# A change to a kernel

A Trainium2 kernel in raw Bass. Each change is traced through the code before it is run; then its result is given, and at the end why.

## The inputs

The reference program's inputs, by name, type and shape:

~~~text
r_dense_features: float32 [512, 128]
ids: int32 [512, 26]
tbl_0: float32 [1000, 128]
tbl_1: float32 [12500, 128]
tbl_2: float32 [1250, 128]
tbl_3: float32 [1000, 128]
tbl_4: float32 [1000, 128]
tbl_5: float32 [1000, 128]
tbl_6: float32 [125000, 128]
tbl_7: float32 [1000, 128]
tbl_8: float32 [1250, 128]
tbl_9: float32 [12500, 128]
tbl_10: float32 [1250, 128]
tbl_11: float32 [1000, 128]
tbl_12: float32 [12500, 128]
tbl_13: float32 [12500, 128]
tbl_14: float32 [12500, 128]
tbl_15: float32 [1000, 128]
tbl_16: float32 [12500, 128]
tbl_17: float32 [1000, 128]
tbl_18: float32 [1000, 128]
tbl_19: float32 [1000, 128]
tbl_20: float32 [12500, 128]
tbl_21: float32 [1000, 128]
tbl_22: float32 [1250, 128]
tbl_23: float32 [1250, 128]
tbl_24: float32 [1250, 128]
tbl_25: float32 [1250, 128]
W_top1: float32 [607, 512]
b_top1: float32 [512]
W_top2: float32 [512, 256]
b_top2: float32 [256]
W_top3: float32 [256, 1]
~~~

## The kernel

This version passes the check below.

~~~python
from contextlib import ExitStack
import concourse.bass as bass
from concourse import mybir
BATCH = 512
FEATURES = 26
DIM = 128
TILE = 128
TILES = BATCH // TILE
HIDDEN1 = 512
HIDDEN2 = 256
SLOT_PITCH = 32
ONEHOT_TABLES = [0, 3, 4, 5, 7, 11, 15]
ONEHOT_ROWS = 1000
ACT_CHUNKS = 1
SLOTS = FEATURES + 1
GATHERED_TABLES = [f for f in range(FEATURES) if f not in ONEHOT_TABLES]
N_ONEHOT = len(ONEHOT_TABLES)
N_GATHERED = len(GATHERED_TABLES)
DENSE_SLOT = N_ONEHOT
FIRST_GATHERED_SLOT = N_ONEHOT + 1
SLOT_FEATURE = ONEHOT_TABLES + [FEATURES] + GATHERED_TABLES
COLUMNS = SLOTS - 1
PAIR_CHUNKS = -(-COLUMNS // 4)
FOLDED_CHUNKS = [2, 4, 5, 6]
FOLDED_WEIGHTS = {2: PAIR_CHUNKS, 4: 4, 5: 5, 6: PAIR_CHUNKS + 1}
WEIGHT_CHUNKS = PAIR_CHUNKS + 2
def place_of(f, k):
    if k < 8:
        return 64 + 16 * (k % 4) + 2 * f + k // 4, PAIR_CHUNKS - 1
    if k < 16:
        return 32 * (k % 4) + 2 * f + k // 4 - 2, 2
    return 32 * (k % 4) + f, k // 4
def dlrm_tower(nc, gather_ids, onehot_ids, onehot_biases, tables, dense_t, w_pairs, w_dense_a, w_dense_b,
               b1, w2, b2, w3, identity, out):
    F32, I32 = mybir.dt.float32, mybir.dt.int32
    F16, F32R = mybir.dt.float16, mybir.dt.float32r
    ALU, ACT = mybir.AluOpType, mybir.ActivationFunctionType
    ROW_CHUNKS = -(-ONEHOT_ROWS // 128)
    DVE_CHUNKS = ROW_CHUNKS - ACT_CHUNKS
    LAST_ROWS = ONEHOT_ROWS - 128 * (ROW_CHUNKS - 1)
    UPPER_BITS = -(1 << 12)
    BATCH_T = 4
    BATCHES = -(-N_GATHERED // BATCH_T)
    BATCH_SIZE = [min(BATCH_T, N_GATHERED - BATCH_T * b) for b in range(BATCHES)]
    GROUP = 4
    DOT_ROWS = (GROUP - 1) * SLOT_PITCH + COLUMNS
    PHASE = 8
    PHASES = TILE // GROUP // PHASE
    FOLDED_TILES = TILES - 2
    WARMING = 56
    CHUNKS1 = HIDDEN1 // 128
    CHUNKS2 = HIDDEN2 // 128
    BANK_BLOCKS = CHUNKS1 - 1
    ctx = ExitStack()
    with ctx:
        def sb(name, shape, dt=F32):
            return ctx.enter_context(nc.sbuf_tensor(name, shape, dt))
        def pb(name, shape):
            return ctx.enter_context(nc.psum_tensor(name, shape, F32))
        def sem(name):
            return ctx.enter_context(nc.semaphore(name))
        gather_idx = sb("gather_idx", [128, TILES, N_GATHERED], I32)
        rows = sb("rows", [128, 2, N_GATHERED, DIM])
        embT = sb("embT", [128, BATCH, SLOT_PITCH])
        pairs = sb("pairs", [128, 2, PAIR_CHUNKS, TILE])
        ident = sb("ident", [128, 128])
        ids_i = sb("ids_i", [128, 2, BATCH], I32)
        ids_h = sb("ids_h", [128, 2, BATCH], F16)
        bias = sb("bias", [128, 2 + ACT_CHUNKS])
        distance = sb("distance", [128, BATCH], F16)
        zeros = sb("zeros", [128, 128], F16)
        table = sb("table", [128, 2, ROW_CHUNKS, DIM])
        masked = sb("masked", [128, 2, ROW_CHUNKS, DIM], I32)
        high = sb("high", [128, 2, ROW_CHUNKS, DIM], F32R)
        low = sb("low", [128, 2, ROW_CHUNKS, DIM], F32R)
        onehot = sb("onehot", [128, 2, ROW_CHUNKS, BATCH], F32R)
        denseT = sb("denseT", [128, BATCH])
        wp = sb("wp", [128, WEIGHT_CHUNKS, HIDDEN1])
        wda = sb("wda", [128, HIDDEN1])
        wdb = sb("wdb", [128, HIDDEN1])
        w2s = sb("w2s", [128, CHUNKS1, HIDDEN2])
        w3s = sb("w3s", [128, CHUNKS2])
        b1s = sb("b1s", [128, CHUNKS1])
        b2s = sb("b2s", [128, CHUNKS2])
        h1 = sb("h1", [128, CHUNKS1, TILE])
        h2 = sb("h2", [128, CHUNKS2, TILE])
        y = sb("y", [1, BATCH])
        turned = [pb(f"turned{i}", [128, BATCH_T, TILE]) for i in range(2)]
        dots = [pb(f"dots{i}", [128, PHASE, 128]) for i in range(2)]
        mlp = [pb(f"mlp{i}", [128, 512]) for i in range(2)]
        selected = [dots[i][:, 0:4, :].rearrange("p a b -> p (a b)") for i in range(2)]
        spread = nc.dram_tensor("spread", (FOLDED_TILES, 2, 128, 2 * TILE), F32, kind="Internal").ap()
        gather_ids_loaded = sem("gather_ids_loaded")
        ident_loaded = sem("ident_loaded")
        bias_loaded = sem("bias_loaded")
        onehot_ids_loaded = [sem(f"onehot_ids_loaded{i}") for i in range(2)]
        table_loaded = [sem(f"table_loaded{i}") for i in range(2)]
        mlp_loaded = sem("mlp_loaded")
        dense_loaded = sem("dense_loaded")
        gathered = [[sem(f"gathered{i}_{b}") for b in range(BATCHES)] for i in range(2)]
        zeros_ready = sem("zeros_ready")
        pad_zeroed = sem("pad_zeroed")
        ids_relative = sem("ids_relative")
        high_ready = sem("high_ready")
        masked_ready = sem("masked_ready")
        low_ready = sem("low_ready")
        onehot_ready = [sem("onehot_ready_act"), sem("onehot_ready_dve")]
        distance_ready = sem("distance_ready")
        table_selected = sem("table_selected")
        table_placed = sem("table_placed")
        slots_ready = sem("slots_ready")
        weights_added = sem("weights_added")
        transposed = sem("transposed")
        batch_placed = [sem("batch_placed_act"), sem("batch_placed_dve")]
        pairs_zeroed = sem("pairs_zeroed")
        dots_done = sem("dots_done")
        dots_copied = [sem("dots_copied_act"), sem("dots_copied_dve")]
        spread_written = sem("spread_written")
        folded = [sem(f"folded{i}") for i in range(2)]
        layer1_done = sem("layer1_done")
        h1_ready = [sem("h1_ready_act"), sem("h1_ready_dve")]
        layer2_done = sem("layer2_done")
        h2_ready = [sem("h2_ready_act"), sem("h2_ready_dve")]
        layer3_done = sem("layer3_done")
        y_ready = sem("y_ready")
        stored = sem("stored")
        PROLOGUE = []
        for i in range(max(N_ONEHOT, BATCHES)):
            if i < N_ONEHOT:
                PROLOGUE.append(("table", 0, i))
            if i < BATCHES:
                PROLOGUE.append(("batch", 0, i))
        def steps(text):
            names = {"D": "dots", "B": "batch", "P": "layer1_dense", "L": "layer1", "M": "layer2", "Y": "layer3"}
            return [(names[w[0]], *map(int, w[1:].split("."))) for w in text.split()]
        STEPS = PROLOGUE + steps("""
            B1.0 B1.1 D0.0 D0.1 D0.2 D0.3 B1.2 B1.3 P0.0 B1.4
            D1.0 D1.1 B2.0 D1.2 D1.3 B2.1 L0.0 M0.0 B2.2 Y0.0 B2.3 P1.0 L1.0 B2.4
            D2.0 D2.1 D2.2 M1.0 D2.3 Y1.0 B3.0 P2.0 B3.1 B3.2 L2.0 B3.3 M2.0 B3.4 Y2.0
            D3.0 D3.1 D3.2 D3.3 P3.0 L3.0 M3.0 Y3.0""")
        def dots_no(t, i):
            return t * PHASES + i
        def batch_no(t, b):
            return t * BATCHES + b
        def batch_placer(n):
            return 0 if n < BATCHES else n % 2
        def placed_by(engine, n):
            return sum(batch_placer(b) == engine for b in range(n))
        MLP_LOADS = [(wda[:, :], w_dense_a), (wdb[:, :], w_dense_b), (b1s[:, :], b1), (b2s[:, :], b2),
                     (w3s[:, :], w3), (w2s[:, :, :], w2)]
        MLP_LOADS += [(wp[:, c, :], w_pairs[:, c, :]) for c in range(WEIGHT_CHUNKS)]
        MLP_LOADED = 16 * len(MLP_LOADS)
        FOLDS = 2
        block = ctx.enter_context(nc.Block())
        @block.sync
        def _(sp):
            def load_ids(i):
                sp.dma_start(ids_i[:, i % 2, :], onehot_ids[i:i + 1, :].broadcast_to([128, BATCH])
                             ).then_inc(onehot_ids_loaded[i % 2], 16)
            sp.dma_start(gather_idx[:, :, :], gather_ids).then_inc(gather_ids_loaded, 16)
            full = 128 * (ROW_CHUNKS - 1)
            for i in range(N_ONEHOT):
                if i >= 2:
                    sp.wait_ge(ids_relative, i - 1)
                if i >= 1:
                    load_ids(i)
                if i >= 2:
                    sp.wait_ge(low_ready, i - 1)
                sp.dma_start(table[:, i % 2, 0:ROW_CHUNKS - 1, :],
                             tables[ONEHOT_TABLES[i]][0:full, :].rearrange("(c p) d -> p c d", p=128)
                             ).then_inc(table_loaded[i % 2], 16)
                if i == 0:
                    sp.wait_ge(pad_zeroed, 1)
                sp.dma_start(table[0:LAST_ROWS, i % 2, ROW_CHUNKS - 1, :],
                             tables[ONEHOT_TABLES[i]][full:ONEHOT_ROWS, :]).then_inc(table_loaded[i % 2], 16)
                if i == 0:
                    load_ids(0)
                    sp.dma_start(bias[:, :], onehot_biases).then_inc(bias_loaded, 16)
                    sp.dma_start(ident[:, :], identity).then_inc(ident_loaded, 16)
                if i == 1:
                    sp.dma_start(denseT[:, :], dense_t).then_inc(dense_loaded, 16)
            for dst, src in MLP_LOADS:
                sp.dma_start(dst, src).then_inc(mlp_loaded, 16)
            for t in range(FOLDED_TILES):
                for engine in range(2):
                    sp.wait_ge(dots_copied[engine], dots_no(t + 1, 0))
                sp.dma_start(spread[t].rearrange("h p x -> p h x"),
                             pairs[:, t % 2, 0:4, :].rearrange("p (h c) s -> p h (c s)", h=2)
                             ).then_inc(spread_written, 16)
                sp.wait_ge(spread_written, 16 * (t + 1))
                sp.dma_start(pairs[64:128, t % 2, PAIR_CHUNKS - 1, :],
                             spread[t, 0].rearrange("(r i) (c s) -> r (i c) s", r=4, c=2)[:, 0:16, :]
                             ).then_inc(folded[t % 2], 16)
                sp.dma_start(pairs[:, t % 2, 2, :],
                             spread[t, 1].rearrange("(r i) (c s) -> r (i c) s", r=4, c=2)[:, 0:32, :]
                             ).then_inc(folded[t % 2], 16)
            sp.wait_ge(y_ready, TILES)
            sp.dma_start(out, y[0:1, :]).then_inc(stored, 16)
            sp.wait_ge(stored, 16)
        @block.gpsimd
        def _(pool):
            nc.gpsimd.memset(embT[:, :, SLOTS:SLOT_PITCH], 0.0).then_inc(slots_ready, 1)
            pool.wait_ge(gather_ids_loaded, 16)
            for t in range(TILES):
                for n in range(N_GATHERED):
                    b = n // BATCH_T
                    if t >= 2 and n % BATCH_T == 0:
                        pool.wait_ge(transposed, batch_no(t - 2, b) + 1)
                    pool.indirect_dma_start(
                        out=rows[:, t % 2, n, :], out_offset=None, in_=tables[GATHERED_TABLES[n]][:, :],
                        in_offset=bass.IndirectOffsetOnAxis(ap=gather_idx[:, t, n:n + 1], axis=0),
                    ).then_inc(gathered[t % 2][b], 16)
        def hidden(m):
            return mlp[m // BANK_BLOCKS][:, (m % BANK_BLOCKS) * TILE:(m % BANK_BLOCKS + 1) * TILE]
        def place_batch(eng, copy, engine, t, b):
            eng.wait_ge(transposed, batch_no(t, b) + 1)
            n, s = BATCH_SIZE[b], FIRST_GATHERED_SLOT + BATCH_T * b
            bank = turned[batch_no(t, b) % 2]
            copy(embT[:, t * TILE:(t + 1) * TILE, s:s + n].rearrange("p b s -> p s b"),
                 bank[:, 0:n, :]).then_inc(batch_placed[engine], 1)
        def copy_dots(eng, copy, engine, t, i):
            n = dots_no(t, i)
            eng.wait_ge(dots_done, n + 1)
            if n == 0:
                eng.wait_ge(pairs_zeroed, 1)
            if t >= 2 and i == 0:
                eng.wait_ge(layer1_done, 2 * (t - 1))
            for j in (2 * engine, 2 * engine + 1):
                height = 32 if j < GROUP - 1 else COLUMNS
                block_of_j = dots[n % 2][32 * j:32 * j + height, :, COLUMNS * j:COLUMNS * (j + 1)]
                for r in range(4):
                    chunks = -(-(COLUMNS - r) // 4)
                    s0 = i * PHASE * GROUP + j
                    last = copy(
                        pairs[32 * r:32 * r + height, t % 2, 0:chunks, s0:s0 + (PHASE - 1) * GROUP + 1:GROUP]
                        .rearrange("p c g -> p g c"),
                        block_of_j[:, :, r::4])
            last.then_inc(dots_copied[engine], 1)
        @block.scalar
        def _(act):
            def copy(dst, src):
                return nc.scalar.copy(dst, src)
            def relate_ids(i):
                act.wait_ge(onehot_ids_loaded[i % 2], 16 * (i // 2 + 1))
                if i >= 2:
                    act.wait_ge(onehot_ready[1], DVE_CHUNKS * (i - 1))
                nc.scalar.activation(ids_h[:, i % 2, :], ids_i[:, i % 2, :], ACT.Identity,
                                     bias=bias[:, 0:1]).then_inc(ids_relative, 1)
            def make_onehot(i):
                act.wait_ge(ids_relative, i + 1)
                if i >= 2:
                    act.wait_ge(table_selected, i - 1)
                for n in range(ACT_CHUNKS):
                    m = i * ACT_CHUNKS + n
                    if m >= 1:
                        act.wait_ge(onehot_ready[0], m)
                    nc.scalar.activation(distance[:, :], ids_h[:, i % 2, :], ACT.Abs,
                                         bias=bias[:, 2 + n:3 + n]).then_inc(distance_ready, 1)
                    act.wait_ge(distance_ready, m + 1)
                    nc.scalar.activation(onehot[:, i % 2, DVE_CHUNKS + n, :], distance[:, :], ACT.Relu,
                                         bias=bias[:, 1:2], scale=-1.0).then_inc(onehot_ready[0], 1)
            def split_high(i):
                act.wait_ge(masked_ready, i + 1)
                if i >= 2:
                    act.wait_ge(table_selected, i - 1)
                nc.scalar.copy(high[:, i % 2, :, :], masked[:, i % 2, :, :].bitcast(F32)).then_inc(high_ready, 1)
            def step(kind, t, i):
                if kind == "table":
                    act.wait_ge(table_selected, i + 1)
                    nc.scalar.copy(embT[:, :, i], selected[i % 2][:, :]).then_inc(table_placed, 1)
                elif kind == "batch" and batch_placer(batch_no(t, i)) == 0:
                    place_batch(act, copy, 0, t, i)
                elif kind == "dots":
                    copy_dots(act, copy, 0, t, i)
                elif kind == "layer1":
                    if t == 0:
                        act.wait_ge(mlp_loaded, MLP_LOADED)
                    act.wait_ge(layer1_done, 2 * t + 1)
                    for m in range(BANK_BLOCKS):
                        last = nc.scalar.activation(h1[:, m, :], hidden(m), ACT.Relu, bias=b1s[:, m:m + 1])
                    last.then_inc(h1_ready[0], 1)
                elif kind == "layer2":
                    act.wait_ge(layer2_done, CHUNKS2 * t + 1)
                    nc.scalar.activation(h2[:, 0, :], mlp[0][:, 0:TILE], ACT.Relu,
                                         bias=b2s[:, 0:1]).then_inc(h2_ready[0], 1)
            act.wait_ge(zeros_ready, 1)
            nc.scalar.activation(distance[:, 0:128], zeros[:, :], ACT.Identity)
            act.wait_ge(bias_loaded, 16)
            relate_ids(0)
            done = 0
            for i in range(N_ONEHOT):
                split_high(i)
                make_onehot(i)
                if i + 1 < N_ONEHOT:
                    relate_ids(i + 1)
                if i:
                    step(*PROLOGUE[done])
                    step(*PROLOGUE[done + 1])
                    done += 2
            for s in STEPS[done:]:
                step(*s)
        @block.vector
        def _(dve):
            def copy(dst, src):
                return nc.vector.tensor_copy(dst, src)
            def make_onehot(i):
                if i >= 2:
                    dve.wait_ge(table_selected, i - 1)
                dve.wait_ge(ids_relative, i + 1)
                for c in range(DVE_CHUNKS):
                    nc.vector.tensor_scalar(onehot[:, i % 2, c, :], ids_h[:, i % 2, :], float(128 * c),
                                            None, ALU.is_equal).then_inc(onehot_ready[1], 1)
            def mask_table(i):
                dve.wait_ge(table_loaded[i % 2], 32 * (i // 2 + 1))
                if i >= 2:
                    dve.wait_ge(high_ready, i - 1)
                nc.vector.tensor_scalar(masked[:, i % 2, :, :], table[:, i % 2, :, :].bitcast(I32), UPPER_BITS,
                                        None, ALU.bitwise_and).then_inc(masked_ready, 1)
            def split_low(i):
                dve.wait_ge(masked_ready, i + 1)
                if i >= 2:
                    dve.wait_ge(table_selected, i - 1)
                nc.vector.tensor_tensor(low[:, i % 2, :, :], table[:, i % 2, :, :],
                                        masked[:, i % 2, :, :].bitcast(F32), ALU.subtract).then_inc(low_ready, 1)
            def step(kind, t, i):
                if kind == "batch" and batch_placer(batch_no(t, i)) == 1:
                    place_batch(dve, copy, 1, t, i)
                elif kind == "dots":
                    copy_dots(dve, copy, 1, t, i)
                elif kind == "layer1":
                    if t == 0:
                        dve.wait_ge(mlp_loaded, MLP_LOADED)
                    dve.wait_ge(layer1_done, 2 * (t + 1))
                    for m in range(BANK_BLOCKS, CHUNKS1):
                        last = nc.vector.tensor_scalar(h1[:, m, :], hidden(m), b1s[:, m:m + 1], 0.0,
                                                       ALU.add, ALU.max)
                    last.then_inc(h1_ready[1], 1)
                elif kind == "layer2":
                    dve.wait_ge(layer2_done, CHUNKS2 * (t + 1))
                    nc.vector.tensor_scalar(h2[:, 1, :], mlp[1][:, 0:TILE], b2s[:, 1:2], 0.0,
                                            ALU.add, ALU.max).then_inc(h2_ready[1], 1)
                elif kind == "layer3":
                    dve.wait_ge(layer3_done, t + 1)
                    nc.vector.tensor_copy(y[0:1, t * TILE:(t + 1) * TILE], mlp[0][0:1, 3 * TILE:4 * TILE]
                                          ).then_inc(y_ready, 1)
            nc.vector.memset(zeros[:, :], 0.0).then_inc(zeros_ready, 1)
            nc.vector.memset(table[:, :, ROW_CHUNKS - 1, :], 0.0).then_inc(pad_zeroed, 1)
            nc.vector.memset(pairs[:, :, :, :], 0.0).then_inc(pairs_zeroed, 1)
            for i in range(N_ONEHOT):
                mask_table(i)
                split_low(i)
                make_onehot(i)
            dve.wait_ge(dense_loaded, 16)
            nc.vector.tensor_copy(embT[:, :, DENSE_SLOT], denseT[:, :]).then_inc(slots_ready, 1)
            dve.wait_ge(mlp_loaded, MLP_LOADED)
            nc.vector.tensor_tensor(wda[:, :], wda[:, :], wdb[:, :], ALU.add).then_inc(weights_added, 1)
            for s in STEPS:
                step(*s)
        @block.tensor
        def _(pe):
            def cols(m):
                return slice(128 * m, 128 * (m + 1))
            def step(kind, t, i):
                if kind == "table":
                    if i >= 2:
                        pe.wait_ge(table_placed, i - 1)
                    for c in range(ROW_CHUNKS):
                        if c < DVE_CHUNKS:
                            pe.wait_ge(onehot_ready[1], i * DVE_CHUNKS + c + 1)
                        else:
                            pe.wait_ge(onehot_ready[0], i * ACT_CHUNKS + c - DVE_CHUNKS + 1)
                        for part, ready in ((high, high_ready), (low, low_ready)):
                            if c == 0:
                                pe.wait_ge(ready, i + 1)
                            last = nc.tensor.matmul(selected[i % 2][:, :], part[:, i % 2, c, :], onehot[:, i % 2, c, :],
                                                    start=(part is high and c == 0),
                                                    stop=(part is low and c == ROW_CHUNKS - 1))
                    last.then_inc(table_selected, 1)
                elif kind == "batch":
                    n = batch_no(t, i)
                    if n == 0:
                        pe.wait_ge(ident_loaded, 16)
                    pe.wait_ge(gathered[t % 2][i], 16 * BATCH_SIZE[i] * (t // 2 + 1))
                    if n >= 2:
                        placer = batch_placer(n - 2)
                        pe.wait_ge(batch_placed[placer], placed_by(placer, n - 1))
                    for m in range(BATCH_SIZE[i]):
                        last = nc.tensor.transpose(turned[n % 2][:, m, :], rows[:, t % 2, BATCH_T * i + m, :],
                                                   ident[:, :])
                    last.then_inc(transposed, 1)
                elif kind == "dots":
                    n = dots_no(t, i)
                    if i == 0:
                        for engine in range(2):
                            pe.wait_ge(batch_placed[engine], placed_by(engine, batch_no(t + 1, 0)))
                    if n == 0:
                        pe.wait_ge(table_placed, N_ONEHOT)
                        pe.wait_ge(slots_ready, 2)
                    if n >= 2:
                        for engine in range(2):
                            pe.wait_ge(dots_copied[engine], n - 1)
                    for g in range(PHASE):
                        s = t * TILE + (i * PHASE + g) * GROUP
                        last = nc.tensor.matmul(dots[n % 2][0:DOT_ROWS, g, 0:GROUP * COLUMNS],
                                                embT[:, s:s + GROUP, :].rearrange("p s k -> p (s k)")[:, 0:DOT_ROWS],
                                                embT[:, s:s + GROUP, 1:SLOTS], start=True, stop=True)
                    last.then_inc(dots_done, 1)
                elif kind == "layer1_dense":
                    if t == 0:
                        pe.wait_ge(mlp_loaded, MLP_LOADED)
                        pe.wait_ge(weights_added, 1)
                    if t >= 1:
                        pe.wait_ge(y_ready, t)
                    for m in range(CHUNKS1):
                        nc.tensor.matmul(hidden(m), wda[:, cols(m)], denseT[:, t * TILE:(t + 1) * TILE],
                                         start=(m % BANK_BLOCKS == 0), stop=False, skip_group_check=True)
                elif kind == "layer1":
                    for engine in range(2):
                        pe.wait_ge(dots_copied[engine], dots_no(t + 1, 0))
                    if t < FOLDED_TILES:
                        pe.wait_ge(folded[t % 2], (t // 2 + 1) * FOLDS * 16)
                        chunks = [(FOLDED_WEIGHTS[c], c) for c in FOLDED_CHUNKS]
                    else:
                        chunks = [(c, c) for c in range(PAIR_CHUNKS)]
                    for m in range(CHUNKS1):
                        for w, c in chunks:
                            last = nc.tensor.matmul(hidden(m), wp[:, w, cols(m)], pairs[:, t % 2, c, :],
                                                    start=False, stop=(c == PAIR_CHUNKS - 1), skip_group_check=True)
                        if m >= BANK_BLOCKS - 1:
                            last.then_inc(layer1_done, 1)
                elif kind == "layer2":
                    pe.wait_ge(h1_ready[0], t + 1)
                    for m in range(CHUNKS2):
                        for c in range(CHUNKS1):
                            if m == 0 and c == BANK_BLOCKS:
                                pe.wait_ge(h1_ready[1], t + 1)
                            last = nc.tensor.matmul(mlp[m][:, 0:TILE], w2s[:, c, 128 * m:128 * (m + 1)],
                                                    h1[:, c, :], start=(c == 0), stop=(c == CHUNKS1 - 1))
                        last.then_inc(layer2_done, 1)
                elif kind == "layer3":
                    for c in range(CHUNKS2):
                        pe.wait_ge(h2_ready[c], t + 1)
                        last = nc.tensor.matmul(mlp[0][0:1, 3 * TILE:4 * TILE], w3s[:, c:c + 1], h2[:, c, :],
                                                start=(c == 0), stop=(c == CHUNKS2 - 1))
                    last.then_inc(layer3_done, 1)
            pe.wait_ge(zeros_ready, 1)
            for _ in range(WARMING):
                nc.tensor.matmul(mlp[0][:, 0:128], zeros[:, :], zeros[:, :], start=True, stop=True)
            for s in STEPS:
                step(*s)
def pair_row(a, b):
    a, b = min(a, b), max(a, b)
    if b == FEATURES:
        return DIM + a
    return DIM + FEATURES + a * (2 * FEATURES - a - 1) // 2 + b - a - 1
def kernel(**inputs):
    import numpy as np
    import concourse.bacc as bacc
    from concourse.bass_utils import run_bass_kernel_spmd
    ids = np.asarray(inputs["ids"])
    w1 = np.asarray(inputs["W_top1"])
    place = np.full((128, WEIGHT_CHUNKS), w1.shape[0])
    for k in range(COLUMNS):
        for f in range(k + 1):
            row = pair_row(SLOT_FEATURE[f], SLOT_FEATURE[k + 1])
            place[32 * (k % 4) + f, k // 4] = row
            partition, chunk = place_of(f, k)
            place[partition, FOLDED_WEIGHTS[chunk]] = row
    padded = np.concatenate([w1, np.zeros((1, HIDDEN1), w1.dtype)])
    arrays = {
        "gather_ids": ids[:, GATHERED_TABLES].reshape(TILES, TILE, N_GATHERED).transpose(1, 0, 2),
        "onehot_ids": ids[:, ONEHOT_TABLES].T,
        "onehot_biases": np.stack([-np.arange(128), np.ones(128)] + [
            np.full(128, -128 * (-(-ONEHOT_ROWS // 128) - ACT_CHUNKS + n)) for n in range(ACT_CHUNKS)
        ], axis=1).astype(np.float32),
        "dense_t": np.asarray(inputs["r_dense_features"]).T,
        "w_pairs": padded[place],
        "w_dense_a": w1[0:DIM],
        "w_dense_b": w1[w1.shape[0] - DIM:],
        "b1": np.asarray(inputs["b_top1"]).reshape(-1, 128).T,
        "w2": np.asarray(inputs["W_top2"]).reshape(-1, 128, HIDDEN2).transpose(1, 0, 2),
        "b2": np.asarray(inputs["b_top2"]).reshape(-1, 128).T,
        "w3": np.asarray(inputs["W_top3"]).reshape(-1, 128).T,
        "identity": np.eye(128, dtype=np.float32),
    }
    arrays |= {f"tbl_{f}": np.asarray(inputs[f"tbl_{f}"]) for f in range(FEATURES)}
    arrays = {n: np.ascontiguousarray(a) for n, a in arrays.items()}
    nc = bacc.Bacc("TRN2", target_bir_lowering=False, num_devices=1)
    aps = {n: nc.dram_tensor(n, a.shape, mybir.dt.from_np(a.dtype), kind="ExternalInput").ap()
           for n, a in arrays.items()}
    out = nc.dram_tensor("out", (1, BATCH), mybir.dt.float32, kind="ExternalOutput").ap()
    dlrm_tower(nc, aps["gather_ids"], aps["onehot_ids"], aps["onehot_biases"],
               [aps[f"tbl_{f}"] for f in range(FEATURES)], aps["dense_t"], aps["w_pairs"], aps["w_dense_a"],
               aps["w_dense_b"], aps["b1"], aps["w2"], aps["b2"], aps["w3"], aps["identity"], out)
    r = run_bass_kernel_spmd(nc, [arrays], core_ids=[0])
    return r.results[0]["out"].reshape(BATCH, 1)
~~~

## The check

Each version is built for the chip and then run in the instruction-level simulator with its race detector on. The run must end, and the outputs must be finite and agree with the reference within bounds. A version can fail by a data race, a semaphore race, a deadlock, NaN or inf, wrong values, a read of memory that it has not written, or a refusal by the build. The simulator fills memory that was never written with NaN and refuses most reads of bytes that still belong to an earlier tile.

## Change 1, to the kernel above

~~~diff
--- before.py
+++ after.py
@@ -46,7 +46,11 @@
     DOT_ROWS = (GROUP - 1) * SLOT_PITCH + COLUMNS
     PHASE = 8
     PHASES = TILE // GROUP // PHASE
-    FOLDED_TILES = TILES - 2
+    LATE_BATCHES = 2
+    LATE_COLUMN = FIRST_GATHERED_SLOT + BATCH_T * (BATCHES - LATE_BATCHES) - 1
+    EARLY_CHUNKS = LATE_COLUMN // 4
+    ALL_DOTS = TILES * PHASES + PHASES // 2
+    FOLDED_TILES = TILES - 1
     WARMING = 56
     CHUNKS1 = HIDDEN1 // 128
     CHUNKS2 = HIDDEN2 // 128
@@ -135,11 +139,19 @@
             return [(names[w[0]], *map(int, w[1:].split("."))) for w in text.split()]
         STEPS = PROLOGUE + steps("""
             B1.0 B1.1 D0.0 D0.1 D0.2 D0.3 B1.2 B1.3 P0.0 B1.4
-            D1.0 D1.1 B2.0 D1.2 D1.3 B2.1 L0.0 M0.0 B2.2 Y0.0 B2.3 P1.0 L1.0 B2.4
-            D2.0 D2.1 D2.2 M1.0 D2.3 Y1.0 B3.0 P2.0 B3.1 B3.2 L2.0 B3.3 M2.0 B3.4 Y2.0
-            D3.0 D3.1 D3.2 D3.3 P3.0 L3.0 M3.0 Y3.0""")
+            D1.0 D1.1 B2.0 D1.2 D1.3 B2.1 L0.0 M0.0 B2.2 Y0.0 B2.3 P1.0 B2.4
+            D2.0 D2.1 D2.2 B3.0 D2.3 L1.0 M1.0 B3.1 Y1.0 P2.0 B3.2
+            D3.0 D3.1 D3.2 D3.3 L2.0 B3.3 M2.0 B3.4 Y2.0 D3.4 D3.5 P3.0 L3.0 L3.1 M3.0 Y3.0""")
         def dots_no(t, i):
             return t * PHASES + i
+        def dots_step(t, i):
+            if t < TILES - 1:
+                return PHASE * i, PHASE, 0, COLUMNS
+            if i < PHASES:
+                return PHASE * i, PHASE, 0, LATE_COLUMN
+            return 2 * PHASE * (i - PHASES), 2 * PHASE, LATE_COLUMN, COLUMNS - LATE_COLUMN
+        def dots_block(n, groups):
+            return dots[n % 2].rearrange("p a b -> p (a b)").rearrange("p (g c) -> p g c", g=groups)
         def batch_no(t, b):
             return t * BATCHES + b
         def batch_placer(n):
@@ -220,6 +232,7 @@
                  bank[:, 0:n, :]).then_inc(batch_placed[engine], 1)
         def copy_dots(eng, copy, engine, t, i):
             n = dots_no(t, i)
+            group, groups, column, columns = dots_step(t, i)
             eng.wait_ge(dots_done, n + 1)
             if n == 0:
                 eng.wait_ge(pairs_zeroed, 1)
@@ -227,14 +240,15 @@
                 eng.wait_ge(layer1_done, 2 * (t - 1))
             for j in (2 * engine, 2 * engine + 1):
                 height = 32 if j < GROUP - 1 else COLUMNS
-                block_of_j = dots[n % 2][32 * j:32 * j + height, :, COLUMNS * j:COLUMNS * (j + 1)]
+                block_of_j = dots_block(n, groups)[32 * j:32 * j + height, :, columns * j:columns * (j + 1)]
                 for r in range(4):
-                    chunks = -(-(COLUMNS - r) // 4)
-                    s0 = i * PHASE * GROUP + j
+                    first = column + (r - column) % 4
+                    count = -(-(column + columns - first) // 4)
+                    s0 = group * GROUP + j
                     last = copy(
-                        pairs[32 * r:32 * r + height, t % 2, 0:chunks, s0:s0 + (PHASE - 1) * GROUP + 1:GROUP]
-                        .rearrange("p c g -> p g c"),
-                        block_of_j[:, :, r::4])
+                        pairs[32 * r:32 * r + height, t % 2, first // 4:first // 4 + count,
+                              s0:s0 + (groups - 1) * GROUP + 1:GROUP].rearrange("p c g -> p g c"),
+                        block_of_j[:, :, first - column::4])
             last.then_inc(dots_copied[engine], 1)
         @block.scalar
         def _(act):
@@ -272,7 +286,7 @@
                     place_batch(act, copy, 0, t, i)
                 elif kind == "dots":
                     copy_dots(act, copy, 0, t, i)
-                elif kind == "layer1":
+                elif kind == "layer1" and (t < TILES - 1 or i == 1):
                     if t == 0:
                         act.wait_ge(mlp_loaded, MLP_LOADED)
                     act.wait_ge(layer1_done, 2 * t + 1)
@@ -327,7 +341,7 @@
                     place_batch(dve, copy, 1, t, i)
                 elif kind == "dots":
                     copy_dots(dve, copy, 1, t, i)
-                elif kind == "layer1":
+                elif kind == "layer1" and (t < TILES - 1 or i == 1):
                     if t == 0:
                         dve.wait_ge(mlp_loaded, MLP_LOADED)
                     dve.wait_ge(layer1_done, 2 * (t + 1))
@@ -346,6 +360,7 @@
             nc.vector.memset(zeros[:, :], 0.0).then_inc(zeros_ready, 1)
             nc.vector.memset(table[:, :, ROW_CHUNKS - 1, :], 0.0).then_inc(pad_zeroed, 1)
             nc.vector.memset(pairs[:, :, :, :], 0.0).then_inc(pairs_zeroed, 1)
+            nc.vector.memset(embT[:, (TILES - 1) * TILE:, LATE_COLUMN + 1:SLOTS], 0.0).then_inc(slots_ready, 1)
             for i in range(N_ONEHOT):
                 mask_table(i)
                 split_low(i)
@@ -390,20 +405,23 @@
                     last.then_inc(transposed, 1)
                 elif kind == "dots":
                     n = dots_no(t, i)
-                    if i == 0:
+                    group, groups, column, columns = dots_step(t, i)
+                    if i == 0 or i == PHASES:
+                        late = LATE_BATCHES if t == TILES - 1 and i == 0 else 0
                         for engine in range(2):
-                            pe.wait_ge(batch_placed[engine], placed_by(engine, batch_no(t + 1, 0)))
+                            pe.wait_ge(batch_placed[engine], placed_by(engine, batch_no(t + 1, 0) - late))
                     if n == 0:
                         pe.wait_ge(table_placed, N_ONEHOT)
-                        pe.wait_ge(slots_ready, 2)
+                        pe.wait_ge(slots_ready, 3)
                     if n >= 2:
                         for engine in range(2):
                             pe.wait_ge(dots_copied[engine], n - 1)
-                    for g in range(PHASE):
-                        s = t * TILE + (i * PHASE + g) * GROUP
-                        last = nc.tensor.matmul(dots[n % 2][0:DOT_ROWS, g, 0:GROUP * COLUMNS],
+                    for g in range(groups):
+                        s = t * TILE + (group + g) * GROUP
+                        last = nc.tensor.matmul(dots_block(n, groups)[0:DOT_ROWS, g, 0:GROUP * columns],
                                                 embT[:, s:s + GROUP, :].rearrange("p s k -> p (s k)")[:, 0:DOT_ROWS],
-                                                embT[:, s:s + GROUP, 1:SLOTS], start=True, stop=True)
+                                                embT[:, s:s + GROUP, 1 + column:1 + column + columns],
+                                                start=True, stop=True)
                     last.then_inc(dots_done, 1)
                 elif kind == "layer1_dense":
                     if t == 0:
@@ -415,18 +433,23 @@
                         nc.tensor.matmul(hidden(m), wda[:, cols(m)], denseT[:, t * TILE:(t + 1) * TILE],
                                          start=(m % BANK_BLOCKS == 0), stop=False, skip_group_check=True)
                 elif kind == "layer1":
-                    for engine in range(2):
-                        pe.wait_ge(dots_copied[engine], dots_no(t + 1, 0))
+                    early = t == TILES - 1 and i == 0
+                    copied = dots_no(t + 1, 0)
                     if t < FOLDED_TILES:
                         pe.wait_ge(folded[t % 2], (t // 2 + 1) * FOLDS * 16)
                         chunks = [(FOLDED_WEIGHTS[c], c) for c in FOLDED_CHUNKS]
+                    elif early:
+                        chunks = [(c, c) for c in range(EARLY_CHUNKS)]
                     else:
-                        chunks = [(c, c) for c in range(PAIR_CHUNKS)]
+                        copied = ALL_DOTS
+                        chunks = [(c, c) for c in range(EARLY_CHUNKS, PAIR_CHUNKS)]
+                    for engine in range(2):
+                        pe.wait_ge(dots_copied[engine], copied)
                     for m in range(CHUNKS1):
                         for w, c in chunks:
                             last = nc.tensor.matmul(hidden(m), wp[:, w, cols(m)], pairs[:, t % 2, c, :],
                                                     start=False, stop=(c == PAIR_CHUNKS - 1), skip_group_check=True)
-                        if m >= BANK_BLOCKS - 1:
+                        if m >= BANK_BLOCKS - 1 and not early:
                             last.then_inc(layer1_done, 1)
                 elif kind == "layer2":
                     pe.wait_ge(h1_ready[0], t + 1)
~~~

### Trace

1. Hunks in order.
   - Constants: `LATE_BATCHES`, `LATE_COLUMN`, `EARLY_CHUNKS` and `ALL_DOTS` are added, and `FOLDED_TILES` goes from 2 to 3, which resizes `spread` and lengthens the sync loop.
   - `STEPS`: tile 3's batches 3 and 4 move behind D3.0-D3.3, D3.4, D3.5 and L3.1 are new, and L1.0, L2.0, M and Y move.
   - Helpers: `dots_step` and `dots_block` are new.
   - `copy_dots`: group and column ranges become variable.
   - ACT and DVE layer1 are skipped for L3.0.
   - DVE gains a memset on `embT`.
   - PE dots: waits and shapes change, and `slots_ready` must reach 3.
   - PE layer1: chunk ranges, the `copied` wait and the `layer1_done` condition change.

2. Constants. There are 7 onehot and 19 gathered tables, so BATCHES = 5 with sizes 4,4,4,4,3, and the first gathered slot is 8. LATE_COLUMN = 8+4*3-1 = 19. EARLY_CHUNKS = 4. ALL_DOTS = 16+2 = 18. Column k is slot k+1, so early columns 0..18 use slots 1..19 (batches 0-2 end at slot 19). Late columns 19..25 use slots 20..26, which batches 3 and 4 fill. The split agrees with the batches.

3. Is the dots numbering still monotonic? D3.0..D3.5 give n = 12..17, in order on all three engines. Each wait `dots_copied >= n - 1` frees the buffer last used by n-2. For n=16, 15 copies means n=14 has left `dots[0]`. For n=17, 16 means n=15 has left `dots[1]`. The final totals are 18, equal to ALL_DOTS.

4. PSUM shapes. Each `dots[i]` holds 1024 fp32, two banks. With groups = 8 the pitch is 128, as before, and early writes take 4*19 = 76 columns. With groups = 16 the pitch is 64 and late writes take 28. Eight groups of 64 fill exactly one bank, so no matmul output crosses a bank. Every matmul has `start=True` and accumulates nothing, so clearing bits elsewhere in the bank harms no sum. `dots_block` calls `rearrange` on the tensor and then splits the merged axis. Both views are contiguous, and reshaping a tensor this way is an ordinary form. Its acceptance on a PSUM handle is the one builder point not shown in the passing code.

5. Copy indices, early (column 0, columns 19). r=0,1,2 give count 5 and r=3 gives ceil(16/4) = 4. The slices `r::4` of 19 have 5,5,5,4 elements. Late (column 19, columns 7):
   - r=0: first 20, count 2, slice `1::4` is {1,5}, chunks 5,6.
   - r=1: first 21, count 2, slice {2,6}, chunks 5,6.
   - r=2: first 22, count 1, slice {3}, chunk 5.
   - r=3: first 19, count 2, slice {0,4}, chunks 4,5.

   Partition 32r and chunk k//4 agree with `place`. Samples: D3.4 has group 0, s0=j, last j+60. D3.5 has group 16, s0=64+j, last 124+j ≤ 127. Full tiles (column 0, columns 26) give the old 7,7,6,6. Shapes match everywhere.

6. Could early D3.x read unwritten `embT`? The stationary operand takes slots 0..31 of three samples and 0..25 of the fourth. In tile 3 slots 20..26 come from `memset(embT[:, 384:, 20:27])`, slots 27..31 from the pool memset, and slots 8..19 from batches 15,16,17. `slots_ready` receives pool 1, DVE 1 and DVE 1, and PE waits for 3, so all three writers are required. The zero rows f=20..25 land where f>k for k≤18, and those weights are the padded zero row.

7. Batch waits. At D3.0 `late` is 2: `placed_by(0,18)` is 5 plus {6,...,16}, which is 11. `placed_by(1,18)` is {5,...,17}, which is 7. B3.0-B3.2 precede D3.0 in `STEPS`. At D3.4, `i == PHASES` and the counts are 12 and 8, after B3.3 (ACT) and B3.4 (DVE). The late dots therefore see real rows and columns.

8. Can placement of batches 3.3 and 3.4 overwrite slots 20..26 while D3.0-D3.3 read them? The copies wait for `transposed` 19 and 20, whose transposes follow D3.3 on PE. The Trainium skill on TensorE says matmuls start and complete in program order, so the reads have finished. The ACT write after the DVE memset is ordered through `slots_ready` at D0.0, then PE, then `transposed`.

9. Folding tile 2. `spread` now has three entries. Sync at t=2 waits for `dots_copied` 12 on both engines, writes `spread[2]`, waits for 48, then issues two loads into slot 0. `folded[0]` reaches 32 for t=0 and 64 after t=2, and L2.0 waits (1+1)*2*16 = 64. Its t=2 increments cannot mix with L0.0's wait for 32, since D2 follows L0.0 on PE. The t=2 copies waited for `layer1_done` 2, so L0.0 has stopped reading slot 0. Weights 7, 4, 5 and 8 in `wp` are not tile-specific. Tile 2's columns are all full before the fold.

10. Is a cycle possible at L2.0? PE runs D3.0-D3.3 and then waits for fold 2. That needs only D0-D2 copies and the sync queue, whose last earlier wait is for tile 1. D3.0's copies need `layer1_done` 4 from L1.0, which precedes D3.0. L1.0 waits `folded[1]` 32, from copies up to 8. B3.3 (n=18) needs batch 16, and B3.4 (n=19) needs batch 17, both placed earlier. M2.0 needs h1 from ACT and DVE, whose lists reach L2.0 after the D3.3 copies. No cycle appears.

11. Slot 1 for tile 3. Fold 1 overwrote chunk 2 and partitions 64..127 of chunk 6. Copies for tile 3 rewrite chunk 2 for f<26 and start after `layer1_done` 4, itself after `folded[1]`. Leftovers in rows 26..31 and chunk 6's upper half are finite and meet zero weights in the unfolded `wp[:, 0:7]`.

12. L3.0 and L3.1. L3.0 waits for 16 copies and reads chunks 0..3, meaning columns 0..15, all early. D3.4 and D3.5 copies may still run, but write only chunks 4,5,6. L3.1 waits for 18 and reads chunks 4..6, including chunk 4's mix of columns 16-18 and 19. Together all seven chunks are added once. P3.0 opens both banks with start at m=0 and m=3, and both L steps use `start=False`, so the partial sums accumulate.

13. `layer1_done`: tiles 0-2 give 6, L3.0 gives none, L3.1 gives 2. ACT waits for 7 and DVE for 8, each run once at i==1. `h1_ready` totals 4 on each, matching M3.0.

14. Moved mlp steps. P2.0 follows Y1.0 with `y_ready` 2, and P3.0 follows Y2.0 with 3. Nothing touches `mlp` between P1.0 and L1.0 or between P2.0 and L2.0, because B and D steps use `turned` and `dots`. ACT's h1 writes for tile 2 wait for `layer1_done` 5, after M1.0's reads on PE. h2 is likewise rewritten only after matmuls of M2.0, which follows Y1.0. Evacuation waits still separate PE from readers by bank.

15. Weighing. No fault was followed to a failure. The riskiest new access is the early stationary read of `embT` slots 20..26 against the memset and the late placements. `pe.wait_ge(slots_ready, 3)` and the `transposed` wait close it. The remaining doubt is the `rearrange` on the bare PSUM handle. The forecast is a pass.

Verdict before the run: it passes the check (chance of passing: 93 in 100).

### Result

The version passed the check.

## Why change 1 passed

A near version read memory that it had not written, or went out of bounds:

~~~text
RuntimeError: Attempt to read data for sbuf tensor embT (id: 8) accessed memory that's partially uninitialized
~~~

From that version to this one:

~~~diff
--- before.py
+++ after.py
@@ -361,4 +361,5 @@
             nc.vector.memset(table[:, :, ROW_CHUNKS - 1, :], 0.0).then_inc(pad_zeroed, 1)
             nc.vector.memset(pairs[:, :, :, :], 0.0).then_inc(pairs_zeroed, 1)
+            nc.vector.memset(embT[:, (TILES - 1) * TILE:, LATE_COLUMN + 1:SLOTS], 0.0).then_inc(slots_ready, 1)
             for i in range(N_ONEHOT):
                 mask_table(i)
@@ -412,5 +413,5 @@
                     if n == 0:
                         pe.wait_ge(table_placed, N_ONEHOT)
-                        pe.wait_ge(slots_ready, 2)
+                        pe.wait_ge(slots_ready, 3)
                     if n >= 2:
                         for engine in range(2):
~~~

The easiest break is D3.0 to D3.3. The new `STEPS` runs them before B3.3 and B3.4, the batches that fill slots 20 to 26 of tile 3. Their moving operand stops at slot 19, but the stationary operand is still `rearrange("p s k -> p (s k)")[:, 0:DOT_ROWS]`. With DOT_ROWS = 122 it spans all 32 slots of three samples and slots 0 to 25 of the fourth.

The near version lacks the memset of `LATE_COLUMN + 1:SLOTS` and waits for `slots_ready` 2. Its run stopped on a read of `embT` that is "partially uninitialized". The message names no instruction; the likely one is D3.0's matmul. The rule, that every byte this matmul reads must have been written, comes from the check's text and the message.

Here the memset writes samples 384 to 511, slots 20 to 26. `pe.wait_ge(slots_ready, 3)` needs all three single increments: the pool memset, this memset and the dense copy. The zeros give dot rows f ≥ 20 in columns k ≤ 18, where `for f in range(k + 1)` places no weight, so the padded zero row multiplies them. The late placements wait for `transposed` 19 and 20, after D3.3 on PE. D3.4 and D3.5 then compute columns 19 to 25 from the real slots. What a chip does is not run.

The trace in hindsight. The forecast was right. Step 6 decided it: it took the full stationary span, named the writers of slots 8 to 31 and closed the read of slots 20 to 26 with `slots_ready` 3. The recount agrees: 11 and 7 placements at D3.0, 12 and 8 at D3.4, `folded[0]` at 64, `layer1_done` at 8, ALL_DOTS 18. The pass settles the one open doubt, whether the builder takes `rearrange` on the bare PSUM handle in `dots_block`. No step rested on left-out lines.

To carry over. When a matmul is moved ahead of the writes of part of a buffer, check the whole span of both operands, not only the narrowed one, and check that the PE wait counts whoever writes the remaining bytes.
